# A change to a kernel

A Trainium2 kernel in raw Bass. Each change is traced through the code before it is run; then its result is given, and at the end why.

## The inputs

The reference program's inputs, by name, type and shape:

~~~text
x: float32 [6250, 32]
src: int32 [100000]
dst: int32 [100000]
edge_attr3_2x32: float32 [100000, 2, 32]
edge_attr_2: float32 [100000, 2]
edge_attr_3: float32 [100000, 3]
L0_gnn_W1a: float32 [32, 64]
L0_gnn_b1a: float32 [64]
L0_gnn_W2a: float32 [64, 64]
L0_gnn_b2a: float32 [64]
L0_gnn_W1b: float32 [64, 64]
L0_gnn_b1b: float32 [64]
L0_gnn_W2b: float32 [64, 32]
L0_gnn_b2b: float32 [32]
L1_gnn_W1: float32 [32, 32]
L1_gnn_b1: float32 [32]
L1_gnn_W2s: float32 [32, 64]
L1_gnn_b2s: float32 [64]
L1_gnn_W2d: float32 [32, 64]
L1_gnn_b2d: float32 [64]
L1_gnn_attn: float32 [1, 2, 32]
L2_gnn_weight: float32 [4, 4, 32, 32]
L3_gnn_stn1_w: float32 [125, 1, 64]
L3_gnn_stn1_b: float32 [64]
L3_gnn_stn2_w: float32 [125, 64, 64]
L3_gnn_stn2_b: float32 [64]
L3_gnn_stn3_w: float32 [64, 64]
L3_gnn_stn3_b: float32 [64]
L3_gnn_stn4_w: float32 [64, 3]
L3_gnn_stn4_b: float32 [3]
L3_gnn_conv_w: float32 [125, 32, 32]
L3_gnn_conv_b: float32 [32]
~~~

## The kernel

This version passes the check below. Parts that the changes do not touch are left out, as marked.

~~~python
from contextlib import ExitStack, contextmanager
import concourse.bass as bass
import concourse.mybir as mybir
import numpy as np
F32 = mybir.dt.float32
BF16 = mybir.dt.bfloat16
I32 = mybir.dt.int32
ALU = mybir.AluOpType
ACT = mybir.ActivationFunctionType
AX = mybir.AxisListType
N, E = 6250, 100000
D_IN, D_HID, HEADS = 32, 64, 2
# ... lines 13 to 17 left out
LO = 128
NB = -(-N // LO)
KEYS = NB + 1
NN = NB * LO
LAST = N - (NB - 1) * LO
T = 8
# ... lines 24 to 32 left out
class Scope:
    def __init__(self, ctx):
        self.ctx = ctx
class Phase:
    def __init__(self, nc):
        self.nc, self.made = nc, []
# ... lines 39 to 42 left out
    def sems(self, *names):
        return [self.sem(n) for n in names]
@contextmanager
def phase(nc):
    ph = Phase(nc)
    with ExitStack() as ctx:
        ph.ctx = ctx
# ... lines 50 to 52 left out
class Chain:
    def __init__(self, eng, sem):
        self.eng, self.sem, self.base, self.n = eng, sem, 0, 0
# ... lines 56 to 61 left out
        self.base, self.n = self.start + i * steps, 0
    def leave(self, count):
        assert self.n == self.steps, (self.n, self.steps)
        self.base, self.n = self.start + count * self.steps, 0
class Landings:
    HALF = T // 2
    def __init__(self, ph, name, buffers):
        self.of = [ph.sems(f"{name}{b}a", f"{name}{b}b") for b in range(buffers)]
        self.seen = ph.sem("paced")
    def pace(self, pool, i, b, t):
        if t % self.HALF == 0:
            before, groups = (len(self.of) - 1, i) if b == 0 else (b - 1, i + 1)
            pool.wait_ge(self.of[before][t // self.HALF], groups * (16 * self.HALF))
            pool.sem_inc(self.seen, 1)
    def landing(self, b, t):
        return self.of[b][t // self.HALF]
    def wait(self, eng, b, groups):
# ... lines 79 to 84 stand in the diff
def pb(k, ph, name, shape, dt=F32):
    return ph.ctx.enter_context(k.nc.psum_tensor(f"{name}_{k.nc.next_id()}", shape, dt))
def dram(k, name, shape, dt=F32):
    return k.nc.dram_tensor(f"{name}_{k.nc.next_id()}", shape, dt).ap()
@contextmanager
def layer(k):
    outer = k.ctx
    with ExitStack() as ctx:
        k.ctx = ctx
        yield
    k.ctx = outer
def edge_parts():
    edge = 0
    for first, count, each in PARTS:
        yield first, count, each, edge
        edge += count * each
def edge_loads(eng, to, of, width, sem):
    for first, count, each, edge in edge_parts():
        flat = of[edge * width:(edge + count * each) * width].rearrange("(p f) -> p f", p=count)
        eng.dma_start(to[first:first + count, 0:each * width], flat).then_inc(sem, 16)
# ... lines 105 to 116 left out
def load_blocks(k, eng, table, g):
    eng.reg_load(k.registers[eng.engine], table[0:1, bass.ds(g * T + LEAD, T)])
# ... lines 119 to 124 left out
def constants_phase(k, weights, both, x):
# ... lines 126 to 139 left out
    with phase(nc) as ph:
# ... lines 141 to 144 left out
        made, own, cleared, loaded = ph.sems("made", "own", "cleared", "loaded")
        with nc.Block() as block:
# ... lines 147 to 152 left out
            def _(sp):
# ... lines 154 to 163 left out
                sp.wait_ge(cleared, 1)
# ... lines 165 to 169 left out
            def _(dve):
                c = Chain(dve, own)
                dve.memset(k.xs[:, NB - 1, :], 0.0).then_inc(cleared, 1)
# ... lines 173 to 185 left out
class HalfWeights:
    WIDE, SLIM, TENT = K3 * D_HID, K3 * D_IN, 16 * D_IN
    def __init__(self, k, stn2_w, conv_w, tent_w):
        self.of = stn2_w, conv_w, tent_w
        self.wide = [dram(k, "wide_w", [LO, self.WIDE], BF16) for _ in range(2)]
        self.slim = dram(k, "slim_w", [LO, self.SLIM + self.TENT], BF16)
# ... lines 192 to 207 left out
    def clear(self, dve):
        dve.memset(self.raw_wide[:, self.WIDE:], 0.0)
        dve.memset(self.raw_slim[0:3 * D_IN, self.SLIM + self.TENT:], 0.0)
        return dve.memset(self.raw_slim[3 * D_IN:, :], 0.0)
# ... lines 212 to 215 left out
    def split(self, dve, c, i):
# ... lines 217 to 219 left out
        second, last_ = slice(D_IN, 2 * D_IN), slice(2 * D_IN, 3 * D_IN)
# ... lines 221 to 236 left out
        to = self.slim[:, 0:self.SLIM].rearrange("p (b a q) -> p b a q", b=5, a=5)
        of = self.thirds[:, 0:self.SLIM].rearrange("p (a b q) -> p b a q", a=5, b=5)
# ... lines 239 to 241 left out
class Sorter:
    def __init__(self, k):
        self.key = sb(k, None, "key", [P, NE + T, 2])
        self.key_i = sb(k, None, "key_i", [P, NE, 2], I32)
        self.head = sb(k, None, "head", [P, NE, 7])
        self.one = [sb(k, None, "one", [P, T, 2 * KEYS], BF16) for _ in range(2)]
        self.run = sb(k, None, "run", [LO, 2 * KEYS])
        k.halves.hold(k)
    def one_hots(self, k, dve, g, b):
        at = self.key[:, bass.ds(g * T, T), :].rearrange("p t a -> p (t a)")
# ... lines 252 to 257 left out
    of = tile[:].rearrange("p t f -> p (t f)")
    eng.dma_start(parts, mid(of, count)).then_inc(sem, 16)
def load_phase(k, s, src, dst, uv, uvw, s_rows):
    nc = k.nc
    with phase(nc) as ph:
# ... lines 263 to 268 left out
        loaded, own, drawn, filled, hot, counted, cleared, weighed = ph.sems(
            "loaded", "own", "drawn", "filled", "hot", "counted", "cleared", "weighed")
        pairs = NE // T // 2
        with nc.Block() as block:
            @block.sync
            def _(sp):
                sp.wait_ge(cleared, 1)
                for n, of in enumerate((src, dst)):
                    edge_loads(sp, raw[n], of, 1, loaded)
                for to, of, width in ((uv_s, uv, 2), (uvw_s, uvw, 3)):
                    edge_loads(sp, to[:].rearrange("p t f -> p (t f)"), of.rearrange("e f -> (e f)"), width, loaded)
# ... lines 280 to 292 left out
            def _(dve):
# ... lines 294 to 297 left out
                dve.memset(uvw_s[:, LEAST:, :], 0.0).then_inc(cleared, 1)
# ... lines 299 to 302 left out
                k.halves.clear(dve)
# ... lines 304 to 329 left out
def starts_phase(k, s, lists):
    nc = k.nc
    rows = G
    with phase(nc) as ph:
# ... lines 334 to 339 left out
        numbered, own, ready, stored, loaded, cleared = ph.sems(
            "numbered", "own", "ready", "stored", "loaded", "cleared")
        with nc.Block() as block:
# ... lines 343 to 346 left out
            def _(dve):
                c = Chain(dve, own)
                dve.memset(ones[:], 1.0)
                for to in (k.of_src, k.of_dst):
                    dve.memset(to[:], 0).then_inc(cleared, 1)
# ... lines 352 to 355 left out
                for n in range(2):
                    at = slice(n * KEYS, (n + 1) * KEYS)
# ... lines 358 to 372 left out
            def _(sp):
# ... lines 374 to 377 left out
                sp.wait_ge(cleared, 2)
                for n, to in enumerate((k.of_src, k.of_dst)):
                    sp.dma_start(to[:, LEAD:LEAD + G * T], lists[n].unsqueeze(0)).then_inc(loaded, 16)
                sp.wait_ge(loaded, 32)
def place_phase(k, s, carried, s_rows, d_rows):
    nc = k.nc
    pairs = NE // T // 2
    with phase(nc) as ph:
        rank_p = [pb(k, ph, f"rank_p{b}", [LO, 2, 512]) for b in range(2)]
        total_p = [pb(k, ph, f"total_p{b}", [LO, 512]) for b in range(2)]
        picked = sb(k, ph, "picked", [P, T, 2 * KEYS])
        slot, slot_i = sb(k, ph, "slot", [P, T, 2]), sb(k, ph, "slot_i", [P, T, 2], I32)
        low, high = sb(k, ph, "low", [P, T, 2], I32), sb(k, ph, "high", [P, T, 2], I32)
        pos_i = [sb(k, ph, "pos_i", [P, T, 2], I32) for _ in range(2)]
        row_now = [sb(k, ph, "row_now", [P, T, S_W]) for _ in range(2)]
        empty = sb(k, ph, "empty", [LO, FILL, D_W])
        k.halves.parts(k, ph)
        hot, ranked, own, placed, headed, seen, fetched, drawn, filled, split, stored = ph.sems(
# ... lines 396 to 401 stand in the diff
            @block.vector
            def _(dve):
                c = Chain(dve, own)
                c.after(dve.memset(empty[:], 0.0))
                dve.memset(empty[:, :, SLO:DLO + 1], -1.0).then_inc(drawn, 1)
                s.one_hots(k, dve, 0, 0).then_inc(hot, 1)
                with dve.Fori(0, pairs) as i:
                    c.enter(i, 2 * 8 + HalfWeights.STEPS)
                    for b in range(2):
                        g = i * 2 + b
                        dve.wait_ge(ranked, g)
                        s.one_hots(k, dve, g + 1, 1 - b).then_inc(hot, 1)
                        dve.wait_ge(ranked, g + 1)
                        c.after(dve.tensor_tensor(
                            picked[:].rearrange("p (c t) h -> p c t h", c=2), at(rank_p, b),
# ... lines 417 to 425 left out
                        scattered.wait(dve, b, i)
# ... lines 427 to 447 left out
            def _(act):
                def heads(i, b):
                    scattered.wait(act, b, i)
# ... lines 451 to 463 left out
            def _(sp):
# ... lines 465 to 467 left out
                        flat = carried[edge * D_HID:(edge + count * each) * D_HID].rearrange("(p f) -> p f", p=count)
                        sp.dma_start(row_now[b][first:first + count, 0:n, HEAD:],
                                     flat[:, bass.ds(g * (T * D_HID), n * D_HID)].rearrange("p (t f) -> p t f", t=n)
                                     ).then_inc(brought[b], 16)
                with sp.Fori(0, pairs - 1) as i:
                    for b in range(2):
                        scattered.wait(sp, b, i)
                        sp.sem_inc(fetched, 1)
                        features(i * 2 + b, b, lambda each: T)
                for b in range(2):
                    g = (pairs - 1) * 2 + b
                    scattered.wait(sp, b, pairs - 1)
                    features(g, b, lambda each: min(T, each - g * T))
                sp.wait_ge(split, pairs)
                k.halves.store(sp, stored)
# ... lines 483 to 488 stand in the diff
                        pool.wait_ge(headed, i * 4 + b * 2 + 2)
# ... lines 490 to 499 stand in the diff
    c.after(dve.tensor_scalar(clipped, pos, 0.0, float(top), ALU.max, ALU.min))
    c.after(dve.tensor_copy(q_i[0], clipped))
    c.after(dve.tensor_copy(q_i[1], q_i[0]))
    c.after(dve.tensor_tensor(q_i[2], q_i[1], clipped, ALU.is_gt))
    c.after(dve.tensor_tensor(clipped, q_i[1], q_i[2], ALU.subtract))
class Spline:
    def __init__(self, k, ph):
        self.whole, self.q, self.over = (sb(k, ph, n, [LO, T, 3]) for n in ("whole", "q", "over"))
        self.q_i = sb(k, ph, "q_i", [LO, T, 3], I32)
        self.side = sb(k, ph, "side", [LO, T, 2, 3])
        self.pair = sb(k, ph, "pair", [LO, T, 2, 2])
        self.flat, self.upper = sb(k, ph, "flat", [LO, T]), sb(k, ph, "upper", [LO, T])
    def cell(self, dve, c, at):
        frac, rest = self.side[:, :, 1, :], self.side[:, :, 0, :]
        c.after(dve.tensor_scalar(frac, at, 4.0, None, ALU.mult))
# ... lines 515 to 530 left out
        for scale, of, more in steps:
# ... lines 532 to 534 left out
class Tent:
    STEPS = 19
    def __init__(self, k, ph):
        self.pos, self.cell, self.q, self.over = (sb(k, ph, n, [LO, T, 2]) for n in ("pos", "cell", "q", "over"))
        self.q_i = sb(k, ph, "q_i", [LO, T, 2], I32)
        self.tent = sb(k, ph, "tent", [LO, T, 2, 2])
        self.flat = sb(k, ph, "flat", [LO, T])
# ... lines 542 to 564 left out
def turn_phase(k, s_rows, d_rows, h16, sums):
    nc = k.nc
    with phase(nc) as ph:
        row = [sb(k, ph, "row", [LO, T, D_W]) for _ in range(4)]
        hot16 = [sb(k, ph, "hot16", [LO, T, LO], BF16) for _ in range(2)]
        hot_s = [sb(k, ph, "hot_s", [LO, T, LO]) for _ in range(2)]
        turned_s = sb(k, ph, "turned_s", [LO, T, LO], BF16)
        basis = [sb(k, ph, "basis", [LO, T, K3 + 1]) for _ in range(2)]
        u, u1 = (sb(k, ph, n, [LO, T, 3, 5]) for n in ("u", "u1"))
        pair = sb(k, ph, "pair", [LO, T, 25])
        sp_ = Spline(k, ph)
        turned_p = pb(k, ph, "turned_p", [LO, T, LO], BF16)
        feat_p = pb(k, ph, "feat_p", [LO, T, LO])
        sum_p = [pb(k, ph, f"sum_p{b}", [LO, 2, 512]) for b in range(2)]
        hot, based, own, turned, copied, widened, picked, joined, summed, ready, seen = ph.sems(
# ... lines 580 to 585 stand in the diff
            @block.sync
            def _(sp):
                with sp.Fori(0, QUADS) as i:
                    for b in range(4):
                        g = i * 4 + b
                        scattered.wait(sp, b, i)
                        sp.sem_inc(ready, 1)
                        sp.wait_ge(based, i * 4 + b)
                        sp.sem_inc(ready, 1)
                        sp.dma_start(row[b][:, :, 0:S_W], group(s_rows, g)).then_inc(loaded[b], 16)
            @block.vector
            def _(dve):
                c = Chain(dve, own)
                c.after(dve.memset(sums[:], 0.0))
                for b in range(2):
                    dve.memset(basis[b][:, :, K3:], 1.0)
                dve.sem_inc(based, 3)
                five = k.column[:, 0:5].unsqueeze(1).unsqueeze(1).broadcast_to([LO, T, 3, 5])
                under = k.column_less[:, 0:5].unsqueeze(1).unsqueeze(1).broadcast_to([LO, T, 3, 5])
                with dve.Fori(0, QUADS) as i:
                    c.enter(i, 4 * (Spline.CELL + 4 + T))
                    for b in range(4):
# ... lines 608 to 623 left out
                        for t in range(T):
                            to = at_block(sums, block_of(k, dve, t))
                            c.after(dve.tensor_tensor(to, to, part(1 - b2, t), ALU.add))
# ... lines 627 to 629 left out
                for t in range(T):
                    to = at_block(sums, block_of(k, dve, t))
                    c.after(dve.tensor_tensor(to, to, part((G - 1) % 2, t), ALU.add))
            @block.tensor
            def _(pe):
# ... lines 635 to 637 left out
                with pe.Fori(0, QUADS) as i:
                    for b in range(4):
# ... lines 640 to 653 left out
                        for t in range(T):
                            m = nc.tensor.matmul(part(b2, t), hot_s[b2][:, t, :], basis[b2][:, t, :], start=True, stop=True)
                        m.then_inc(summed, 1)
            @block.scalar
            def _(act):
                with act.Fori(0, QUADS) as i:
                    for b in range(4):
                        g = i * 4 + b
                        act.wait_ge(turned, g + 1)
                        nc.scalar.copy(turned_s[:], turned_p[:]).then_inc(copied, 1)
                        nc.scalar.copy(hot_s[b % 2][:], hot16[b % 2][:]).then_inc(widened, 1)
                        act.wait_ge(loaded[b], i * 16 + 16)
                        act.sem_inc(seen, 1)
                        nc.scalar.copy(k.head_s[:, tiles(g), 0:7], row[b][:, :, 0:7])
                        nc.scalar.copy(k.head_s[:, tiles(g), 7:8], row[b][:].bitcast(I32)[:, :, DST:DST + 1])
                        act.wait_ge(picked, g + 1)
# ... lines 670 to 688 stand in the diff
    nc = k.nc
    with phase(nc) as ph:
        row = [sb(k, ph, "row", [LO, T, D_W]) for _ in range(4)]
        hot_d = [sb(k, ph, "hot_d", [LO, T, LO], BF16) for _ in range(2)]
        acc_p = pb(k, ph, "acc_p", [LO, 4, 512])
        acc = acc_p[:].rearrange("p a (h f) -> p (a h) f", f=D_IN)
        hot, kept, summed, ready, seen, own = ph.sems("hot", "kept", "summed", "ready", "seen", "own")
        loaded = [ph.sem(f"loaded{b}") for b in range(4)]
        with nc.Block() as block:
            @block.sync
            def _(sp):
                with sp.Fori(0, QUADS) as i:
                    for b in range(4):
                        sp.wait_ge(summed, i * 4 + (b + 1))
                        sp.sem_inc(ready, 1)
                        sp.wait_ge(kept, i * 8 + (2 * b + 2))
                        sp.sem_inc(ready, 1)
# ... lines 706 to 716 left out
            def _(act):
                act.sem_inc(kept, 8)
                with act.Fori(0, QUADS) as i:
                    for b in range(4):
                        act.wait_ge(loaded[b], i * 16 + 16)
                        act.sem_inc(seen, 1)
# ... lines 723 to 741 left out
def store_nodes_phase(k, table, src):
    nc = k.nc
    with phase(nc) as ph:
        stored = ph.sem("stored")
        with nc.Block() as block:
            @block.sync
            def _(sp):
                sp.dma_start(table.rearrange("(j p) f -> p j f", p=LO), src).then_inc(stored, 16)
                sp.wait_ge(stored, 16)
def dense_phase(k, src, K, layers, finish, behind=None):
    nc = k.nc
    S = len(layers)
    chunks = [(4 * n, min(4, NB - 4 * n)) for n in range(-(-NB // 4))]
    C_out = layers[-1][2]
    with phase(nc) as ph:
# ... lines 757 to 761 left out
        turned, back, taken, own = ph.sems("turned", "back", "taken", "own")
        copied = [ph.sem(f"copied{s}") for s in range(S + 1)]
        made = [ph.sem(f"made{s}") for s in range(S)]
        with nc.Block() as block:
# ... lines 766 to 796 left out
            def _(act):
                for step in range(len(chunks) + S):
                    for s in range(S, -1, -1):
# ... lines 800 to 808 left out
                        else:
# ... lines 810 to 813 left out
                            nc.scalar.activation(stage[s][b][:, 0:w], made_p[s - 1][b][:, 0:w],
                                                 ACT.Relu if relu else ACT.Identity,
                                                 bias=bias if bias is not None else 0.0).then_inc(copied[s], 1)
            @block.vector
            def _(dve):
                c = Chain(dve, own)
                for n, (first, count) in enumerate(chunks):
# ... lines 821 to 823 left out
                    if behind is not None:
# ... lines 825 to 830 left out
def split_to(k, of, C, to):
    rest = sb(k, None, "rest", [LO, 4, C])
    def behind(dve, c, first, count):
        now, over = slice(first, first + count), rest[:, 0:count, :]
        part = lambda n: to[:, now, n * C:(n + 1) * C]
        c.after(dve.tensor_copy(part(0), of[:, now, :]))
        c.after(dve.tensor_tensor(over, of[:, now, :], part(0), ALU.subtract))
        c.after(dve.tensor_copy(part(1), over))
        c.after(dve.tensor_tensor(over, over, part(1), ALU.subtract))
        c.after(dve.tensor_copy(part(2), over))
# ... lines 841 to 843 left out
        to = dest[:, first:first + count, :]
# ... lines 845 to 858 left out
def norm_phase(k, x, dest):
    nc = k.nc
    with phase(nc) as ph:
        mean, var, root = (sb(k, ph, n, [LO, NB]) for n in ("mean", "var", "root"))
        cent, sq = sb(k, ph, "cent", [LO, NB, D_IN]), sb(k, ph, "sq", [LO, NB, D_IN])
        own, ready, rooted = ph.sems("own", "ready", "rooted")
# ... lines 865 to 882 left out
def elu_phase(k, v, C, bias=None, degree=None):
    nc = k.nc
    with phase(nc) as ph:
        low, d = sb(k, ph, "low", [LO, NB, C]), sb(k, ph, "d", [LO, NB])
        own, ready, exped = ph.sems("own", "ready", "exped")
# ... lines 888 to 900 left out
def mean_and_bias(dve, c, v, C, bias, degree, d):
    if degree is not None:
# ... lines 903 to 905 left out
    if bias is not None:
        c.after(dve.tensor_tensor(v[:], v[:], mid(bias, NB), ALU.add))
class Table:
    STEPS = 4
    def __init__(self, k, ph, src, K, weights, C, rows, side, wide, piece, table, tail=None):
        self.k, self.src, self.K, self.C, self.rows, self.side = k, src, K, C, rows, side
        self.wide, self.step, self.tail, self.piece = wide, wide - 1, tail, piece
        self.cells = (side - 1) // self.step
        self.unit = wide * C + (tail.shape[2] if tail is not None else 0)
        most = 512 // (side * C)
        self.counts = [min(most, rows - r) for r in range(0, rows, most)]
        self.starts = [most * q for q in range(len(self.counts))]
        self.pieces = -(-len(self.counts) // piece)
        self.flat = table.rearrange("(j p c) f -> p j (c f)", j=NB, p=LO)
        self.banks = 5
        self.copies = LO // K
        self.stacks = (0, LO, 2 * LO, K) if K == D_HID else (0, LO, 2 * LO)
        self.weights_of = weights
        self.weights = [sb(k, ph, "weights", [LO, rows * side * C], BF16) for _ in weights]
        if K == D_HID:
            first, third = self.weights
            self.terms = ((0, first, LO), (1, first, LO), (2, first, LO), (3, third, LO), (2, third, K))
        else:
            self.terms = tuple((n, self.weights[0], LO) for n in range(3))
        self.now = [sb(k, ph, "now", [LO, 3, self.copies, K], BF16) for _ in range(2)]
        self.rest = [sb(k, ph, "rest", [LO, K]) for _ in range(2)]
        self.turned = [sb(k, ph, "turned", [LO, len(self.stacks), LO], BF16) for _ in range(2)]
        self.z = [sb(k, ph, "z", [LO, min(rows, piece * most) * self.cells * self.unit]) for _ in range(2)]
        self.turned_p = pb(k, ph, "turned_p", [LO, 8, LO], BF16)
        self.made_p = [pb(k, ph, f"made_p{n}", [LO, 512]) for n in range(self.banks)]
        self.taken, self.seen, self.flipped, self.copied, self.made, self.out = ph.sems(
            "taken", "seen", "flipped", "copied", "made", "out")
        self.ready, self.weighed = ph.sem("ready"), ph.sem("weighed")
        self.stored = ph.sems("stored0", "stored1")
    def sync(self, sp):
        for to, of in zip(self.weights, self.weights_of):
            sp.dma_start(to[:], of).then_inc(self.weighed, 16)
        sp.wait_ge(self.weighed, 16 * len(self.weights))
    def three(self, dve, c, of, b):
        to, rest = self.now[b], self.rest[b][:]
        part = lambda n: to[:, n]
        as_part = lambda x: mid(x, self.copies)
        dve.sem_inc(self.ready, 1)
        c.after(dve.tensor_copy(part(0), as_part(of)))
        c.after(dve.tensor_tensor(rest, of, to[:, 0, 0], ALU.subtract))
        c.after(dve.tensor_copy(part(1), as_part(rest)))
        c.after(dve.tensor_tensor(rest, rest, to[:, 1, 0], ALU.subtract))
        dve.tensor_copy(part(2), as_part(rest)).then_inc(self.taken, 1)
    def scalar(self, act, g, b, i):
# ... lines 955 to 958 left out
        for h in range(self.pieces):
# ... lines 960 to 964 left out
            act.sem_inc(self.seen, 1)
            if self.tail is not None:
# ... lines 967 to 975 left out
            act.sem_inc(self.seen, 1)
# ... lines 977 to 980 left out
    def tensor(self, pe, g, b):
        nc, parts, banks, one = self.k.nc, len(self.counts), self.banks, self.side * self.C
        pe.wait_ge(self.taken, g + 1)
        pe.sem_inc(self.ready, 1)
# ... lines 985 to 1003 left out
def table_phase(k, *args, **kw):
    with phase(k.nc) as ph:
        table = Table(k, ph, *args, **kw)
        own = ph.sem("own")
        with k.nc.Block() as block:
            @block.sync
            def _(sp):
                table.sync(sp)
            @block.vector
            def _(dve):
                c = Chain(dve, own)
                table.three(dve, c, table.src[:, 0, :], 0)
                table.three(dve, c, table.src[:, 1, :], 1)
                with dve.Fori(0, NB // 2 - 1) as i:
                    c.enter(i, 2 * Table.STEPS)
                    for b in range(2):
                        dve.wait_ge(table.flipped, i * 2 + (b + 1))
                        g = i * 2 + (b + 2)
                        table.three(dve, c, table.src[:, bass.ds(g, 1), :].rearrange("p a k -> p (a k)"), b)
                    c.leave(NB // 2 - 1)
                dve.wait_ge(table.flipped, NB - 2)
                table.three(dve, c, table.src[:, NB - 1, :], 0)
            @block.scalar
            def _(act):
                with act.Fori(0, NB // 2) as i:
                    for b in range(2):
                        table.scalar(act, i * 2 + b, b, i)
                table.scalar(act, NB - 1, 0, NB // 2)
                table.finish(act)
            @block.tensor
            def _(pe):
                pe.wait_ge(table.weighed, 16 * len(table.weights))
                with pe.Fori(0, NB // 2) as i:
                    for b in range(2):
                        table.tensor(pe, i * 2 + b, b)
                table.tensor(pe, NB - 1, 0)
class Convolution:
    def __init__(self, k, K, C, wide):
        self.K, self.C, self.wide = K, C, wide
        cells = 4 // (wide - 1)
        self.piece = {2: 3, 3: 5}[wide]
        self.span = {2: 7 * 2, 3: 20}[wide]
        self.table = dram(k, "corners", [NN * cells * 25 * wide // (2 if wide == 2 else 1), C * (2 if wide == 2 else 1)])
    def making(self, h, weights):
        return h, self.K, weights, self.C, 25, 5, self.wide, self.piece, self.table
AHEAD = 3
class Indices:
    def __init__(self, k, ph, of, buffers=4):
        self.of, self.ahead = of, buffers - 1
        self.now = [sb(k, ph, "now", [LO, T], I32) for _ in range(buffers)]
        self.ready, self.seen = ph.sem("indexed"), ph.sem("seen")
    def put(self, dve, g, b):
        dve.sem_inc(self.seen, 1)
        dve.tensor_copy(self.now[b][:], self.of[:, tiles(g)]).then_inc(self.ready, 1)
# ... lines 1058 to 1084 stand in the diff
        got = [sb(k, ph, "got", [LO, T, 3 * D_HID], BF16) for _ in range(4)]
        hot_d = [sb(k, ph, "hot_d", [LO, T, LO], BF16) for _ in range(2)]
# ... lines 1087 to 1103 stand in the diff
                indices.first(dve)
                for n in range(2):
                    other.three(dve, c, other.src[:, n, :], n)
                c.after(dve.memset(dest[:], 0.0))
                def group_of(i, b):
                    g, b2 = i * 4 + b, b % 2
                    one_hot(k, dve, hot_d[b2][:], k.lo_d[:, tiles(g)]).then_inc(hot, 1)
                    dve.wait_ge(summed, g + 1)
                    load_blocks(k, dve, k.of_dst, g - 1)
                    for t in range(T):
                        to = at_block(dest, block_of(k, dve, t))
                        c.after(dve.tensor_tensor(to, to, sum_p[1 - b2][:, t, :], ALU.add))
                    indices.put(dve, g + 3, (b + 3) % 4)
                    head = k.head_s[:, tiles(g), :]
                    node = head[:, :, 7]
# ... lines 1119 to 1141 left out
            def sums(pe, i, b):
                g, b2 = i * 4 + b, b % 2
                pe.wait_ge(hot, g + 1)
                gathered.wait(pe, b, i + 1)
                for t in range(T):
                    for n in range(3):
                        m = nc.tensor.matmul(sum_p[b2][:, t, :], hot_d[b2][:, t, :], got[b][:, t, n * D_HID:(n + 1) * D_HID],
# ... lines 1149 to 1174 left out
def tent_phase(k, table, t16, dest):
    nc = k.nc
    W = 2 * D_IN + 4
    with phase(nc) as ph:
        got = [sb(k, ph, "got", [LO, T, 2 * W]) for _ in range(4)]
        msg = [sb(k, ph, "msg", [LO, T, D_IN]) for _ in range(2)]
        hot16 = [sb(k, ph, "hot16", [LO, T, LO], BF16) for _ in range(2)]
        hot_s = [sb(k, ph, "hot_s", [LO, T, LO]) for _ in range(2)]
        turned_s = sb(k, ph, "turned_s", [LO, T, LO], BF16)
        here, there = sb(k, ph, "here", [LO, T, 3]), sb(k, ph, "there", [LO, T, 3])
        uvw = sb(k, ph, "uvw", [LO, T, 3])
        spline = Spline(k, ph)
        turned_p = pb(k, ph, "turned_p", [LO, T, LO], BF16)
        here_p = pb(k, ph, "here_p", [LO, T, 64])
        acc_p = pb(k, ph, "acc_p", [LO, 4, 512])
        acc = acc_p[:].rearrange("p a (h f) -> p (a h) f", f=D_IN)
        hot, based, turned, copied, widened, picked, summed, own, seen = ph.sems(
# ... lines 1192 to 1198 stand in the diff
                spare.begin(pool)
                with pool.Fori(0, QUADS) as i:
                    for b in range(4):
                        pool.wait_ge(indices.ready, i * 4 + (b + 1))
                        pool.sem_inc(seen, 1)
                        gather(pool, got, table, indices, i, b, gathered, spare)
            @block.vector
            def _(dve):
                c = Chain(dve, own)
                indices.first(dve)
                with dve.Fori(0, QUADS) as i:
                    c.enter(i, 4 * (2 + 4 + Spline.CELL + Spline.CORNERS[2]))
                    for b in range(4):
                        g, b2 = i * 4 + b, b % 2
                        indices.put(dve, g + 3, (b + 3) % 4)
                        dve.wait_ge(summed, g)
                        one_hot(k, dve, hot16[b2][:], k.head_s[:, tiles(g), SLO]).then_inc(hot, 1)
                        gathered.wait(dve, b, i + 1)
                        v = got[b][:].rearrange("p t (c f) -> p t c f", c=2)
                        dve.tensor_copy(there[:], v[:, :, 0, 2 * D_IN:2 * D_IN + 3])
                        for n in range(2):
                            part = v[:, :, n, 0:2 * D_IN].rearrange("p t (d f) -> p t d f", d=2)
                            m = dve.tensor_tensor(part, part, last(k.tent_w[:, tiles(g), 2 * n:2 * n + 2], D_IN), ALU.mult)
# ... lines 1222 to 1261 left out
                            m = nc.tensor.matmul(at_block(acc, block_of(k, pe, t)), hot_s[b2][:, t, :], msg[b2][:, t, :],
                                                 start=False, stop=False)
                        m.then_inc(summed, 1)
                close_sums(k, acc_p, 4).then_inc(summed, 1)
def spline_phase(k, conv, dest, fresh):
    nc = k.nc
    C, span, paired = conv.C, conv.span, conv.wide == 2
    bufs = 4 if paired else 2
    banks = 4 if C == D_IN else 7
    with phase(nc) as ph:
        got = [sb(k, ph, "got", [LO, T, span * C]) for _ in range(bufs)]
        msg = [sb(k, ph, "msg", [LO, T, C]) for _ in range(2)]
        hot_s = [sb(k, ph, "hot_s", [LO, T, LO]) for _ in range(2)]
        acc_p = pb(k, ph, "acc_p", [LO, banks, 512])
        acc = acc_p[:].rearrange("p a (h f) -> p (a h) f", f=C)
# ... lines 1277 to 1283 stand in the diff
            if fresh:
                spline.cell(dve, c, k.head_s[:, tiles(g), UVW:SRC])
                spline.corners(dve, c, k.head_s[:, tiles(g), 7], weight[b][:], indices.now[b][:], conv.wide)
                dve.sem_inc(indices.ready, 1)
            else:
                indices.put(dve, g, b)
        def weights(g, b, n):
            return weight[b][:, :, n:n + 2] if fresh else k.spline_w[:, tiles(g), n:n + 2]
        def corner(g, a, b, d, n):
            first = ((b * 5 + a) * 2 if paired else a * 15 + b * 3) * C + d * C
            return window(g[:], first, [(span * C, T), (C, n), (1, C)])
        with nc.Block() as block:
            @block.gpsimd
            def _(pool):
                if spare is not None:
                    spare.begin(pool)
                with pool.Fori(0, G // bufs) as i:
                    for b in range(bufs):
                        pool.wait_ge(indices.ready, i * bufs + (b + 1))
                        pool.sem_inc(seen, 1)
                        gather(pool, got, conv.table, indices, i, b, gathered, spare)
            @block.vector
            def _(dve):
# ... lines 1307 to 1309 left out
                with dve.Fori(0, G // bufs) as i:
                    c.enter(i, bufs * (3 + (Spline.CELL + Spline.CORNERS[3] if fresh else 0)))
                    for b in range(bufs):
# ... lines 1313 to 1316 left out
                        gathered.wait(dve, b, i + 1)
                        at = got[b]
# ... lines 1319 to 1349 left out
class Splits:
    STEPS = 4
    def __init__(self, k, ph, shape):
        self.rest, self.seen = sb(k, ph, "rest", shape), ph.sem("seen")
    def put(self, dve, c, of, to):
        rest = self.rest[:]
        dve.sem_inc(self.seen, 1)
# ... lines 1357 to 1361 left out
def score_phase(k, table, feat, d_rows, a):
    nc = k.nc
    H = T * HEADS
    with phase(nc) as ph:
        got = [sb(k, ph, "got", [LO, T, D_HID]) for _ in range(4)]
# ... lines 1367 to 1370 left out
        both, lrelu = sb(k, ph, "both", [LO, T, D_HID]), sb(k, ph, "lrelu", [LO, T, D_HID])
        e, z, less = (sb(k, ph, n, [LO, T, HEADS]) for n in ("e", "z", "less"))
        e16 = sb(k, ph, "e16", [LO, 3, H], BF16)
        e_t = sb(k, ph, "e_t", [3 * H, LO], BF16)
        top16, exp16 = (sb(k, ph, n, [LO, T, 3, HEADS], BF16) for n in ("top16", "exp16"))
        chosen = sb(k, ph, "chosen", [3 * H, H, LO], BF16)
        row_of, row_i = sb(k, ph, "row_of", [3 * H, 1]), sb(k, ph, "row_i", [3 * H, 1], I32)
        own_big = sb(k, ph, "own_big", [LO, HEADS, LO], BF16)
        none_big = sb(k, ph, "none_big", [LO, 512], BF16)
        splits = Splits(k, ph, [LO, T, HEADS])
        turned_p = pb(k, ph, "turned_p", [LO, T, LO], BF16)
        dst_p = pb(k, ph, "dst_p", [LO, T, D_HID])
        spread_p = pb(k, ph, "spread_p", [LO, 4, 4, LO])
        e_p = pb(k, ph, "e_p", [3 * H, 1024], BF16)
        top_p = pb(k, ph, "top_p", [LO, 512])
        names = ("hot", "turned", "copied", "based", "split", "e_turned", "e_copied", "spread", "topped", "top_picked",
                 "less", "exped", "exp_split", "summed", "multiplied", "own", "seen", "fetched", "prepared", "started")
        (hot, turned, copied, based, split, e_turned, e_copied, spread, topped, top_picked,
# ... lines 1389 to 1394 stand in the diff
        attn = mid(k.w["attn"][:], T)
        def per_head(x):
            return x[:].rearrange("p t (h f) -> p t h f", h=HEADS)
        def three(x):
            return lambda n: x[:, :, n, :]
        with nc.Block() as block:
            @block.sync
            def _(sp):
                with sp.Fori(0, QUADS) as i:
                    for b in range(4):
                        sp.wait_ge(stored[b], i * 32)
                        sp.sem_inc(fetched, 1)
                        sp.dma_start(prod[b][:], group(d_rows, i * 4 + b)[:, :, HEAD:S_W]).then_inc(loaded[b], 16)
# ... lines 1408 to 1418 stand in the diff
                indices.first(dve)
                for g in range(2):
                    one_hot(k, dve, hot_d[g][:], k.lo_d[:, tiles(g)]).then_inc(hot, 1)
                dve.memset(none_big[:], -BIG / LO)
                dve.tensor_scalar(own_big[:], mid(k.ident[:], HEADS), BIG, None, ALU.mult)
                dve.wait_ge(prepared, 1)
                c.after(dve.tensor_scalar(row_i[:], row_i[:], H - 1, None, ALU.bitwise_and))
                c.after(dve.tensor_copy(row_of[:], row_i[:]))
                dve.tensor_scalar(chosen[:], k.column[0:3 * H, 0:H].unsqueeze(2).broadcast_to([3 * H, H, LO]),
                                  row_of[:], None, ALU.is_equal).then_inc(prepared, 1)
                with dve.Fori(0, QUADS) as i:
                    c.enter(i, 4 * (4 + Splits.STEPS + 1 + 1 + Splits.STEPS + 2 + Splits.STEPS))
                    for b in range(4):
                        g = i * 4 + b
                        indices.put(dve, g + 3, (b + 3) % 4)
                        gathered.wait(dve, b, i + 1)
                        dve.wait_ge(based, g + 1)
                        c.after(dve.tensor_tensor(both[:], got[b][:], dst_p[:], ALU.add))
# ... lines 1437 to 1441 left out
                        c.after(dve.tensor_tensor(prod[b][:], prod[b][:], got[b][:], ALU.mult))
# ... lines 1443 to 1481 left out
            def _(pe):
# ... lines 1483 to 1487 left out
                with pe.Fori(0, QUADS) as i:
                    for b in range(4):
                        g, after = i * 4 + b, (b + 1) % 4
                        pe.wait_ge(split, g + 1)
                        pe.sem_inc(started, 1)
# ... lines 1493 to 1511 left out
            def copies(act, b, g, count):
                act.wait_ge(turned, g + 1)
                act.wait_ge(stored[b], count)
                act.sem_inc(seen, 1)
# ... lines 1516 to 1518 left out
            def _(act):
# ... lines 1520 to 1522 left out
                with act.Fori(0, QUADS) as i:
                    for b in range(4):
# ... lines 1525 to 1532 left out
                        act.sem_inc(seen, 1)
# ... lines 1534 to 1537 left out
def factors_phase(k, lists, a):
    nc = k.nc
    M = G * T
    with phase(nc) as ph:
        block_i, block_f = sb(k, ph, "block_i", [LO, M], I32), sb(k, ph, "block_f", [LO, M + 2])
        same, apart = sb(k, ph, "same", [LO, M + 1]), sb(k, ph, "apart", [LO, M + 1])
        up, down, less, part = (sb(k, ph, n, [LO, M, HEADS]) for n in ("up", "down", "less", "part"))
        splits = Splits(k, ph, [LO, M, HEADS])
        loaded, own, ready, exped = ph.sems("loaded", "own", "ready", "exped")
# ... lines 1547 to 1550 left out
        with nc.Block() as block:
# ... lines 1552 to 1555 left out
            def _(dve):
# ... lines 1557 to 1572 left out
                dve.sem_inc(ready, 1)
                dve.wait_ge(exped, 1)
                c.after(dve.tensor_tensor(part[:], less[:], sums, ALU.mult))
                for h in range(HEADS):
                    dve.tensor_tensor_scan(out=head(up[:], h), data0=same[:, 0:M], data1=head(part[:], h), initial=0.0,
                                           op0=ALU.mult, op1=ALU.add)
                    m = dve.tensor_tensor_scan(out=head(down[:], h, True), data0=back(same[:, 1:]), data1=head(part[:], h, True),
                                               initial=0.0, op0=ALU.mult, op1=ALU.add)
                c.after(m)
                c.after(dve.tensor_tensor(down[:], down[:], part[:], ALU.subtract))
                c.after(dve.tensor_tensor(part[:], up[:], down[:], ALU.add))
                c.after(dve.tensor_scalar(part[:], part[:], 1e-9, None, ALU.max))
                c.after(dve.reciprocal(part[:], part[:]))
                c.after(dve.tensor_tensor(part[:], part[:], less[:], ALU.mult))
                splits.put(dve, c, part[:], lambda n: a.factor16[:, 0:M, n, :])
# ... lines 1588 to 1591 left out
def message_phase(k, a, dest):
    nc = k.nc
    H = T * HEADS
    with phase(nc) as ph:
# ... lines 1596 to 1607 left out
        chosen, hot, picked, weighed, exped, based, summed, own, fetched, seen = ph.sems(
            "chosen", "hot", "picked", "weighed", "exped", "based", "summed", "own", "fetched", "seen")
        loaded = [ph.sem(f"loaded{b}") for b in range(4)]
        per_head = lambda x: x[:].rearrange("p t (h f) -> p (t h) f", h=HEADS)
        with nc.Block() as block:
            @block.sync
            def _(sp):
                with sp.Fori(0, QUADS) as i:
                    for b in range(4):
                        sp.wait_ge(summed, i * 4 + (b + 3))
                        sp.sem_inc(fetched, 1)
# ... lines 1619 to 1645 left out
            def _(dve):
# ... lines 1647 to 1658 left out
                with dve.Fori(0, QUADS) as i:
                    c.enter(i, 4 * 5)
                    for b in range(4):
                        g, b2 = i * 4 + b, b % 2
                        dve.sem_inc(seen, 1)
# ... lines 1664 to 1680 left out
            def _(act):
                with act.Fori(0, QUADS) as i:
                    for b in range(4):
                        act.wait_ge(loaded[b], i * 32 + 32)
                        act.wait_ge(weighed, i * 4 + (b + 1))
                        act.sem_inc(fetched, 1)
# ... lines 1687 to 1691 left out
class Attention:
# ... lines 1693 to 1698 left out
def gin_layers(k, s_rows, d_rows, making):
    nc, w, xs = k.nc, k.w, k.xs
    with layer(k):
        b = sb(k, None, "b", [LO, NB, D_HID])
        with layer(k):
# ... lines 1704 to 1721 left out
            table = dram(k, "node_rows", [NN, 3 * D_HID], BF16)
            store_nodes_phase(k, table, b16[:])
        a = sb(k, None, "a", [LO, NB, D_HID])
        with layer(k):
            second_sum_phase(k, table, a, making)
# ... lines 1727 to 1729 left out
def attention_layer(k, d_rows, lists):
    w, xs = k.w, k.xs
    with layer(k):
# ... lines 1733 to 1739 left out
        table = dram(k, "node_rows", [NN, D_HID])
        with layer(k):
            feat = sb(k, None, "feat", [LO, NB, 2 * D_HID])
            dense_phase(k, h, D_IN, [(w["W2"][:], w["b2"][:], 2 * D_HID, False)], copy_to(feat))
            store_nodes_phase(k, table, feat[:, :, 0:D_HID])
            score_phase(k, table, feat, d_rows, a)
        a.factor16 = sb(k, None, "factor16", [LO, (G + 1) * T, 3, HEADS], BF16)
        def clear(dve, c, ph):
            dve.memset(a.factor16[:, G * T:], 0.0)
        dve_phase(k, clear)
# ... lines 1750 to 1764 left out
def last_layers(k, conv, t32):
    w, xs = k.w, k.xs
    with layer(k):
        h, y = sb(k, None, "h", [LO, NB, D_IN]), sb(k, None, "y", [LO, NB, D_IN])
        norm_phase(k, xs, h)
        table = dram(k, "patches", [NN * 12, 2 * D_IN + 4])
        table_phase(k, h, D_IN, [k.halves.slim[:, HalfWeights.SLIM:]], D_IN, 4, 4, 2, 1, table, tail=t32[:, :, 0:4])
        t16 = sb(k, None, "t16", [LO, NB, D_IN], BF16)
        split_phase(k, t32[:, :, 0:3], 3, t16)
        tent_phase(k, table, t16, y)
# ... lines 1775 to 1783 left out
def program(nc, x, src, dst, edge_attr3_2x32, edge_attr_2, edge_attr_3, W1a, b1a, W2a, b2a, W1b, b1b, W2b, b2b,
# ... lines 1785 to 1789 left out
    with ExitStack() as ctx:
# ... lines 1791 to 1816 left out
        def clear(dve, c, ph):
            dve.memset(k.head_s[:, G * T:, :], 0.0)
            dve.memset(k.lo_d[:, G * T:], -1.0)
            dve.memset(k.src_d[:, G * T:], 0)
            dve.memset(k.tent_i[:, G * T:], 0)
            dve.memset(t32[:], 0.0)
        dve_phase(k, clear)
# ... lines 1824 to 1849 left out
def kernel(**inputs):
# ... lines 1851 to 1856 left out
    for name in _INS:
        a = _np.ascontiguousarray(inputs[name])
        arrays[f"in_{name}_dram"] = a
        args.append(nc.dram_tensor(f"in_{name}_dram", a.shape, _mybir.dt.from_np(a.dtype), kind="ExternalInput").ap())
    args.append(nc.dram_tensor("out_dram", (N, D_IN), F32, kind="ExternalOutput").ap())
# ... lines 1862 to 1864 left out
~~~

## The check

Each version is built for the chip and then run in the instruction-level simulator with its race detector on. The run must end, and the outputs must be finite and agree with the reference within bounds. A version can fail by a data race, a semaphore race, a deadlock, NaN or inf, wrong values, a read of memory that it has not written, or a refusal by the build. The simulator fills memory that was never written with NaN and refuses most reads of bytes that still belong to an earlier tile.

## Change 1, to the kernel above

~~~diff
--- before.py
+++ after.py
@@ -79,6 +79,20 @@
         eng.wait_ge(self.of[b][0], groups * (16 * self.HALF))
         eng.sem_inc(self.seen, 1)
         eng.wait_ge(self.of[b][1], groups * (16 * self.HALF))
+class Spare:
+    WIDTH = 192
+    def __init__(self, k, ph):
+        self.of = sb(k, ph, "spare", [LO, T, self.WIDTH])
+        self.cleared, self.seen = ph.sems("cleared", "spared")
+    def begin(self, pool):
+        pool.sem_inc(self.cleared, T)
+    def again(self, pool, g, t):
+        if t % (T // 2) == 0:
+            pool.sem_inc(self.seen, 1)
+            pool.wait_ge(self.cleared, g * T + (t + T // 2))
+            pool.sem_inc(self.seen, 1)
+    def clear(self, pool, t):
+        pool.memset(self.of[:, t, :], 0.0).then_inc(self.cleared, 1)
 def sb(k, ph, name, shape, dt=F32):
     ctx = ph.ctx if ph is not None else k.ctx
     return ctx.enter_context(k.nc.sbuf_tensor(f"{name}_{k.nc.next_id()}", shape, dt))
@@ -396,6 +410,7 @@
             "hot", "ranked", "own", "placed", "headed", "seen", "fetched", "drawn", "filled", "split", "stored")
         brought = ph.sems("brought0", "brought1")
         scattered = Landings(ph, "scattered", 2)
+        spare = Spare(k, ph)
         def at(x, b):
             return x[b][0:P, :, 0:4 * 2 * KEYS].rearrange("p c (t h) -> p c t h", t=4)
         with nc.Block() as block:
@@ -483,6 +498,7 @@
                 sp.wait_ge(stored, HalfWeights.STORES)
             @block.gpsimd
             def _(pool):
+                spare.begin(pool)
                 with pool.Fori(0, pairs) as i:
                     for b in range(2):
                         pool.wait_ge(placed, i * 2 + b + 1)
@@ -490,10 +506,12 @@
                         pool.wait_ge(brought[b], i * 32 + 32)
                         pool.sem_inc(seen, 1)
                         for t in range(T):
+                            spare.again(pool, i * 2 + b, t)
                             scattered.pace(pool, i, b, t)
                             pool.indirect_dma_start(
                                 out=s_rows, out_offset=bass.IndirectOffsetOnAxis(ap=pos_i[b][:, t, 0:1], axis=0),
                                 in_=row_now[b][:, t, :], in_offset=None).then_inc(scattered.landing(b, t), 16)
+                            spare.clear(pool, t)
                 for b in range(2):
                     scattered.wait(pool, b, pairs)
 def floor_clipped(dve, c, pos, clipped, q_i, top):
@@ -580,6 +598,7 @@
             "hot", "based", "own", "turned", "copied", "widened", "picked", "joined", "summed", "ready", "seen")
         loaded = [ph.sem(f"loaded{b}") for b in range(4)]
         scattered = Landings(ph, "scattered", 4)
+        spare = Spare(k, ph)
         def part(b, t):
             return sum_p[b][:, t // 4, (t % 4) * (K3 + 1):(t % 4 + 1) * (K3 + 1)]
         with nc.Block() as block:
@@ -670,19 +689,21 @@
                         nc.scalar.copy(row[b][:].bitcast(BF16)[:, :, 2 * S_W:], feat_p[:, :, 0:3 * D_IN]).then_inc(joined, 1)
             @block.gpsimd
             def _(pool):
+                spare.begin(pool)
                 with pool.Fori(0, QUADS) as i:
                     for b in range(4):
                         pool.wait_ge(loaded[b], i * 16 + 16)
                         pool.wait_ge(joined, i * 4 + b + 1)
                         pool.sem_inc(seen, 1)
                         to = row[b][:].bitcast(I32)
-                        scattered.wait(pool, (b + 3) % 4, i + (1 if b > 0 else 0))
-                        pool.sem_inc(seen, 1)
                         for t in range(T):
+                            spare.again(pool, i * 4 + b, t)
+                            scattered.pace(pool, i, b, t)
                             pool.indirect_dma_start(
                                 out=d_rows, out_offset=bass.IndirectOffsetOnAxis(ap=to[:, t, DPOS:DPOS + 1], axis=0),
                                 in_=row[b][:, t, :], in_offset=None, bounds_check=SLOTS - 1,
                                 oob_is_err=False).then_inc(scattered.landing(b, t), 16)
+                            spare.clear(pool, t)
                 for b in range(4):
                     scattered.wait(pool, b, QUADS)
 def first_sum_phase(k, d_rows, dest):
@@ -1058,27 +1079,15 @@
     def first(self, dve):
         for g in range(self.ahead):
             self.put(dve, g, g)
-class Spare:
-    def __init__(self, k, ph, width):
-        self.of = sb(k, ph, "spare", [LO, 2, T, width])
-        self.cleared, self.seen = ph.sems("cleared", "spared")
-    def begin(self, pool):
-        pool.sem_inc(self.cleared, 2 * T)
-    def again(self, pool, g):
-        pool.sem_inc(self.seen, 1)
-        pool.wait_ge(self.cleared, g * T + T)
-        pool.sem_inc(self.seen, 1)
-    def clear(self, pool, b, t):
-        pool.memset(self.of[:, b % 2, t, :], 0.0).then_inc(self.cleared, 1)
 def gather(pool, to, table, indices, i, b, gathered, spare=None):
-    if spare is not None:
-        spare.again(pool, i * len(to) + b)
     for t in range(T):
         gathered.pace(pool, i, b, t)
+        if spare is not None:
+            spare.again(pool, i * len(to) + b, t)
         pool.indirect_dma_start(out=to[b][:, t, :], out_offset=None, in_=table,
                                 in_offset=bass.IndirectOffsetOnAxis(ap=indices.now[b][:, t:t + 1], axis=0)).then_inc(gathered.landing(b, t), 16)
         if spare is not None:
-            spare.clear(pool, b, t)
+            spare.clear(pool, t)
 def second_sum_phase(k, table, dest, making):
     nc = k.nc
     with phase(nc) as ph:
@@ -1087,17 +1096,19 @@
         sum_p = [pb(k, ph, f"sum_p{b}", [LO, T, D_HID]) for b in range(2)]
         hot, summed, own, seen = ph.sems("hot", "summed", "own", "seen")
         gathered = Landings(ph, "gathered", 4)
+        spare = Spare(k, ph)
         indices = Indices(k, ph, k.src_d)
         tent = Tent(k, ph)
         other = Table(k, ph, *making)
         with nc.Block() as block:
             @block.gpsimd
             def _(pool):
+                spare.begin(pool)
                 with pool.Fori(0, QUADS) as i:
                     for b in range(4):
                         pool.wait_ge(indices.ready, i * 4 + (b + 1))
                         pool.sem_inc(seen, 1)
-                        gather(pool, got, table, indices, i, b, gathered)
+                        gather(pool, got, table, indices, i, b, gathered, spare)
             @block.vector
             def _(dve):
                 c = Chain(dve, own)
@@ -1192,7 +1203,7 @@
             "hot", "based", "turned", "copied", "widened", "picked", "summed", "own", "seen")
         gathered = Landings(ph, "gathered", 4)
         indices = Indices(k, ph, k.tent_i)
-        spare = Spare(k, ph, 192)
+        spare = Spare(k, ph)
         with nc.Block() as block:
             @block.gpsimd
             def _(pool):
@@ -1277,7 +1288,7 @@
         hot, based, summed, own, seen = ph.sems("hot", "based", "summed", "own", "seen")
         gathered = Landings(ph, "gathered", bufs)
         indices = Indices(k, ph, None if fresh else k.spline_i, bufs)
-        spare = Spare(k, ph, 1) if paired else None
+        spare = Spare(k, ph) if paired else None
         spline = Spline(k, ph) if fresh else None
         weight = [sb(k, ph, "weight", [LO, T, 8]) for _ in range(bufs)] if fresh else None
         def prepare(dve, c, g, b):
@@ -1389,6 +1400,7 @@
          lessened, exped, exp_split, summed, multiplied, own, seen, fetched, prepared, started) = (ph.sem(n) for n in names)
         gathered = Landings(ph, "gathered", 4)
         loaded, stored = ([ph.sem(f"{n}{b}") for b in range(4)] for n in ("loaded", "stored"))
+        spare = Spare(k, ph)
         indices = Indices(k, ph, k.src_d)
         top_of = top_p[:, 0:6 * T].rearrange("p (t s h) -> p t s h", t=T, s=3)
         sum_of = top_p[:, 64:64 + 6 * T].rearrange("p (t s h) -> p t s h", t=T, s=3)
@@ -1408,11 +1420,12 @@
             @block.gpsimd
             def _(pool):
                 nc.gpsimd.iota(row_i[:], pattern=[[1, 1]], base=0, channel_multiplier=1).then_inc(prepared, 1)
+                spare.begin(pool)
                 with pool.Fori(0, QUADS) as i:
                     for b in range(4):
                         pool.wait_ge(indices.ready, i * 4 + (b + 1))
                         pool.sem_inc(seen, 1)
-                        gather(pool, got, table, indices, i, b, gathered)
+                        gather(pool, got, table, indices, i, b, gathered, spare)
             @block.vector
             def _(dve):
                 c = Chain(dve, own)
~~~

### Trace

**Step 1. The hunks in order.**
- H1: a new `Spare` ahead of `sb`: one buffer `[LO, T, 192]` fp32, semaphores `cleared` and `spared`.
- H2 to H4: `place_phase` makes a `Spare`, calls `begin`, and around each scatter to `s_rows` calls `again` and `clear`.
- H5 and H6: `turn_phase` makes a `Spare`; the whole-group `scattered.wait(pool, (b + 3) % 4, ...)` and one `sem_inc(seen)` go; `again`, `pace` and `clear` come in per t.
- H7: the old `Spare` goes (two halves, width argument). `gather` calls `again` per t after `pace`, and `clear(pool, t)`.
- H8: `second_sum_phase` gains a `Spare`, `begin`, and passes it to `gather`.
- H9 and H10: the tent and spline phases use the new constructor.
- H11 and H12: `score_phase` gains a `Spare`, with `begin` after the `iota`.

**Step 2. Names and signatures.** `Spare.__init__` uses `sb`, defined below it, and `T`, defined near the top; both are looked up at call time. Every printed constructor is `Spare(k, ph)`. `clear` takes `(pool, t)` and `again` takes `(pool, g, t)`, and all printed calls match. The tent and spline phases keep their `spare.begin(pool)`. No stale caller is printed.

**Step 3. Does the single buffer let two memsets of one slot overlap?**
The GPSIMD page warns that consecutive Pool instructions are not a barrier between its cores; in this kernel the semaphore does the work. `begin` gives 8. Just before memset (g, t), 8 + 8g + t increments have been issued.
- g=0, t=0: the wait is for 4, met by the 8 of `begin`. t=4: the wait is for 8, met as well. Memsets 0 to 7 touch fresh slots.
- g=1, t=0: the wait is for 12, so four memsets must have finished, which are slots 0 to 3 of g=0. Slots 0 to 3 are rewritten next. t=4: the wait is for 16, so all eight of g=0 are done before slots 4 to 7.
- Middle, g=50, t=0: the wait is for 404, so 396 memsets have finished: 49 whole groups (392) and slots 0 to 3 of group 49. t=4: 408, so 400 memsets, groups 0 to 49.
- The last group has the same form.
The line `pool.wait_ge(self.cleared, g * T + (t + T // 2))` orders every rewrite of a slot after its last write.

**Step 4. Can a wait on `cleared` be met by the wrong increments?**
All increments come from Pool: the one `sem_inc` of 8, then the memsets. At the wait for 12, memsets of slots 4 to 7 may also have counted. Would slot 5 counting before slot 3 spoil it? The PSUM page calls the GpSimdE queue strict FIFO, and per core the instructions run in order; an instruction completes only when all eight cores are done. Memset n+1 therefore cannot complete before memset n, because each core does n first. The count names a prefix, and `begin` precedes the loop. No second engine touches this semaphore.

**Step 5. Can the wait starve?**
At (g, 0) the total that will arrive without further issue is 8 + 8g, and the wait asks 8g + 4. At (g, 4) it is 12 + 8g against 8g + 8. There is a slack of four both times, so no deadlock. Neither threshold depends on a DMA.

**Step 6. `turn_phase`, the removed wait.**
Before, group g waited for both halves of group g-1. Now `pace` does this at t=0 and t=4:
- i=0, b=0: `before` = 3, groups = 0, wait for 0.
- i=0, b=1, t=0: `of[0][0]` ≥ 64; t=4: `of[0][1]` ≥ 64. Each half receives 4 × 16 = 64 per turn.
- i=5, b=0: `of[3][h]` ≥ 320, after five turns. b=3: `of[2][h]` ≥ 384.
- Last i = QUADS-1, b=3: `of[2][h]` ≥ 64·QUADS.
The `before, groups` line of `pace` gives these. Scatters 0 to 3 of group g may now be in flight with 4 to 7 of group g-1. At most eight remain outstanding, as within a group before.

**Step 7. What relied on the removed wait?**
First, the reuse of `row[b]`. The load is guarded by `scattered.wait(sp, b, i)`, which asks both halves of `of[b]` for i·64, meaning all earlier scatters out of that buffer. The later writes into `row[b]` by the other engines follow `loaded[b]`, itself after that wait. The reuse does not lean on Pool's wait.
Second, the counts. The next increments on `of[b][0]` come only after `pool.wait_ge(loaded[b], i * 16 + 16)`, which follows sync's wait. Two rounds never mix on one landing semaphore, and partial counts from different rounds cannot satisfy 64·n. The DMA page's warning about two DMAs sharing a semaphore bites only on intermediate thresholds; 64 requires all four.
Third, rows of `d_rows`. Could rows from two neighbouring groups coincide? The positions come from `DPOS`, computed in lines left out. Eight scatters of one group were already mutually unordered, and `bounds_check=SLOTS - 1` drops rows out of range. A repeated position across groups would need a rank shared by two edges, which would also lose a row. The printed lines show none, though the filler rows' `DPOS` is unseen.
Fourth, the end: `for b in range(4): scattered.wait(pool, b, QUADS)` stays, so all landings precede the end of the phase.

**Step 8. Adjacent waits.**
In `turn_phase` the `joined` wait is followed by `sem_inc(seen)`, then `again`'s own increment, its wait, another increment, then `pace`'s wait and increment, then the scatter. In `gather`, `pace` ends in an increment before `again` starts. `paced` is bumped by several engines, but no printed line waits on it, nor on `spared`.

**Step 9. Operands.**
`self.of[:, t, :]` is SBUF fp32 `[128, 192]`; `memset` is a Pool operation and PSUM is not touched. Nobody reads the buffer, so unwritten bytes cannot matter. In `score_phase` the `iota` still increments `prepared` first, and `begin` touches a different semaphore. The index `i * 2 + b` in `place_phase` runs the groups in issue order, matching `g`.

**Step 10. Phase end.**
The last memsets have no semaphore wait after them. Could the next phase reuse those bytes early? The exit of `phase` (lines 50 to 52) and the builder's block end are not printed. The memory is private to the phase, and in-order Pool work in a later phase still follows them per core. This stays a small open point.

**Step 11. Space.**
A `Spare` is 8 × 192 × 4 = 6144 bytes per partition. Tent falls from 12288; paired spline grows from 64; place, turn, second sum and score each gain 6144. In second sum, `got` is 12288, `hot_d` 4096 and `dest` 49 × 256 = 12544. In paired spline with C=32, `got` is 4 × 8 × 448 × 4 = 57344. The persistent tensors and `FILL`, `D_W` are left out, so no total can be formed. `place_phase`, with the sorter and half weights alive, is the least certain. Semaphores grow by two in a phase of about forty.

**Step 12. Weighing.**
No certain fault was met. The riskiest new access is the memset of one slot eight memsets after its previous write, closed by the `cleared` wait in `again`. Next is the looser pacing of the `d_rows` scatter, closed for the reuse of `row[b]` by `scattered.wait(sp, b, i)` and for the phase end by the final waits. What remains is an unseen space total and unseen filler positions. The forecast is that the version will pass.

Verdict before the run: it passes the check (chance of passing: 82 in 100).

### Result

The version passed the check. It also gave the right result on a Trainium2 chip.

## Why change 1 passed

A near version failed with a data race:

~~~text
RaceCondition: Serialization hazard (Pool instruction with Q7 core 2 writing SBUF partitions 32-47 then Pool instruction with Q7 core 0 writing SBUF partitions 32-47): the earlier instruction is Pool instruction #4906 and engine Pool is only synchronized with Pool instructions through #4905 when the current instruction issues; two Q7 cores both reading, or both writing, the same 16 SBUF partitions at the same time can corrupt data and hang the Pool engine (seen on trn2 hardware). Make the Pool engine wait for the earlier instruction's completion before it issues the current one.
Earlier instruction:
[cut]
~~~

From that version to this one (the hunks that bear on the fault; 4 others are left out):

~~~diff
--- before.py
+++ after.py
@@ -83,15 +83,15 @@
     WIDTH = 192
     def __init__(self, k, ph):
-        self.of = sb(k, ph, "spare", [LO, 2, 2, self.WIDTH])
+        self.of = sb(k, ph, "spare", [LO, T, self.WIDTH])
         self.cleared, self.seen = ph.sems("cleared", "spared")
     def begin(self, pool):
-        pool.sem_inc(self.cleared, 2 * T)
-    def again(self, pool, g):
-        pool.sem_inc(self.seen, 1)
-        pool.wait_ge(self.cleared, g * T + T)
-        pool.sem_inc(self.seen, 1)
-    def clear(self, pool, b, t):
-        part = slice(32 * (t % 4), 32 * (t % 4 + 1))
-        pool.memset(self.of[part, b % 2, t // 4, :], 0.0).then_inc(self.cleared, 1)
+        pool.sem_inc(self.cleared, T)
+    def again(self, pool, g, t):
+        if t % (T // 2) == 0:
+            pool.sem_inc(self.seen, 1)
+            pool.wait_ge(self.cleared, g * T + (t + T // 2))
+            pool.sem_inc(self.seen, 1)
+    def clear(self, pool, t):
+        pool.memset(self.of[:, t, :], 0.0).then_inc(self.cleared, 1)
 def sb(k, ph, name, shape, dt=F32):
     ctx = ph.ctx if ph is not None else k.ctx
~~~

The easiest break was a Pool memset touching partitions that another Q7 core was still writing. Cores are counted from the operand's start partition, as the message shows with core 0 writing partitions 32-47.

The near version cleared `self.of[part, b % 2, t // 4, :]` with `part` starting at 0, 32, 64 or 96, so with `t` = 1 core 0 writes partitions 32-47. The message sets this against an earlier instruction whose core 2 writes 32-47, that is, one starting at partition 0 and reaching past partition 32. The near memsets are 32 wide and use only cores 0 and 1, so the earlier instruction is something else. It is likely the `iota` on `row_i` in `score_phase`, with 3 * H = 48 partitions. Its `prepared` increment is awaited by `dve`, and no printed line makes Pool wait for it before the first group's memsets. The message does not name the pair.

In this version, `pool.memset(self.of[:, t, :], 0.0)` starts at 0 on all 128 partitions. Core 2 then owns 32-47 in both instructions, and each core runs its shares in order. The rule on two cores at one 16-partition group comes from the message. The `cleared` wait counts only memsets and `begin`; in the first group `begin` alone meets it, so it orders nothing between the `iota` and the first memsets. Under the looser `turn_phase` pacing, the reuse of `row[b]` is kept safe by `scattered.wait(sp, b, i)` and the phase end by the final waits.

The trace in hindsight. The counts recompute: 404 - 8 = 396 memsets, slack 4 at both waits, 6144 bytes per `Spare`.

The decisive risk was only partly reached. Step 3 cited the page's cross-core warning but closed it with the `cleared` wait, and step 9 looked at the `iota` only for its semaphore. Neither said that start partition 0 keeps each core on its own partitions. Step 10's "still follows them per core" answers the message's rule on two cores at one 16-partition group only where the start partitions agree, which it did not check.

Steps 7, 10 and 11 rested on left-out lines (`DPOS`, the phase exit, persistent tensors). The result settles that the space fits and that no fault from the fillers or phase end showed on the tested inputs.

To carry over. When Pool instructions are added, compare the start partition of each with that of earlier Pool work not yet waited for, even on different buffers: equal starts keep each Q7 core on its own 16 partitions, while a slice starting at 32 moves core 0 onto partitions that core 2 may still be writing.
